# Building the normalised-feature operands of the cosine product with ScalarE copies and SBUF-to-SBUF DMAs instead of matmuls with `twice`

A Trainium2 kernel in raw Bass, reviewed for correctness before it was run.

## The reference

~~~python
import numpy as np
import jax
import jax.numpy as jnp
def _softmax(x, axis=-1):
    return jax.nn.softmax(x, axis=axis)
def _gelu(x):
    return jax.nn.gelu(x, approximate=True)
def _silu(x):
    return jax.nn.silu(x)
def _sigmoid(x):
    return jax.nn.sigmoid(x)
def _layernorm(x, axis=-1, eps=1e-5):
    m = jnp.mean(x, axis=axis, keepdims=True)
    v = jnp.var(x, axis=axis, keepdims=True)
    return (x - m) / jnp.sqrt(v + eps)
def _scatter_add(tgt, idx, src, axis=0):
    return tgt.at[idx].add(src)
def _segment_sum(src, seg, n):
    return jax.ops.segment_sum(src, seg, n)
kernel_name = 'mk_adj_resnorm_d4_adj_64_3a7f29'
def setup_inputs(seed: int = 0):
    np.random.seed(seed)
    _w = jnp.asarray
    def _rec_inputs():
        import jax
        import jax.numpy as jnp
        _gk = jax.random.key(seed)
        x = -0.000929 + 1 * jax.random.normal(jax.random.fold_in(_gk, 1), (3327, 64), jnp.float32)
        _a = jax.random.bernoulli(jax.random.fold_in(_gk, 2), 0.00240457, (3327, 3327))
        _a = jnp.logical_or(_a, jnp.swapaxes(_a, -1, -2))
        _a = jnp.logical_or(_a, jnp.eye(3327, dtype=bool))
        _af = _a.astype(jnp.float32)
        _af = _af * jax.random.uniform(jax.random.fold_in(_gk, 3), (3327, 3327), jnp.float32, 0.05, 1)
        adj = _af
        return x, adj
    x, adj = _rec_inputs()
    def _L0_gnn_setup():
        import jax, jax.numpy as jnp
        import numpy as np
        HOP = 2
        N = 16384
        HIDDEN = 64
        key = jax.random.key(seed)
        k1, k2, k3 = jax.random.split(key, 3)
        user_embs = jax.random.normal(k1, (N, HIDDEN), dtype=jnp.float32)
        adj = jax.random.uniform(k2, (N, N), dtype=jnp.float32)
        limit = float(np.sqrt(6.0 / (2 * HIDDEN + HIDDEN)))
        W = jax.random.uniform(k3, (HOP, 2 * HIDDEN, HIDDEN), dtype=jnp.float32, minval=-limit, maxval=limit)
        return {'user_embs': user_embs, 'adj': adj, 'W': W}
    _L0_gnn_all = _L0_gnn_setup()
    _L0_gnn_in = {k: v for k, v in _L0_gnn_all.items() if k in ('W', )}
    del _L0_gnn_all
    def _L1_gnn_setup():
        import jax, jax.numpy as jnp
        import numpy as np
        N = 10000
        DIM = 64
        F_CONST = 1.0
        B_CONST = 0.1
        R_CONST = 0.01
        key = jax.random.key(seed)
        k1, k2 = jax.random.split(key)
        t = jnp.zeros((1,), dtype=jnp.float32)
        x = jax.random.uniform(k1, (N, DIM), dtype=jnp.float32)
        A = jax.random.uniform(k2, (N, N), dtype=jnp.float32)
        return {'t': t, 'x': x, 'A': A}
    _L1_gnn_all = _L1_gnn_setup()
    _L1_gnn_in = {k: v for k, v in _L1_gnn_all.items() if k in ('t', )}
    del _L1_gnn_all
    def _L2_gnn_setup():
        import jax, jax.numpy as jnp
        import numpy as np
        N, D_IN, D_OUT = (8192, 64, 64)
        MAX_NEIGH = 100
        DECAY = 0.5
        key = jax.random.key(seed)
        k1, k2, k3, k4 = jax.random.split(key, 4)
        stdv = 1.0 / np.sqrt(D_OUT)
        inputs = {'input': jax.random.normal(k1, (N, D_IN), dtype=jnp.float32), 'adj': jax.random.randint(k2, (N, N), 0, 2).astype(jnp.float32), 'weight': jax.random.uniform(k3, (D_IN, D_OUT), minval=-stdv, maxval=stdv, dtype=jnp.float32), 'bias': jax.random.uniform(k4, (D_OUT,), minval=-stdv, maxval=stdv, dtype=jnp.float32)}
        return inputs
    _L2_gnn_all = _L2_gnn_setup()
    _L2_gnn_in = {k: v for k, v in _L2_gnn_all.items() if k in ('weight', 'bias', )}
    del _L2_gnn_all
    def _L3_gnn_setup():
        import jax, jax.numpy as jnp
        import numpy as np
        N = 4096
        D = 64
        NUM_LAYERS = 2
        THETA0 = 0.000244
        THETA_MAX = 0.0003
        LAM = 0.1
        TAU = 1.0
        EPS = 1e-06
        H_DENSITY = 0.005
        def _safe_norm(x, axis):
            return jnp.sqrt(jnp.maximum(jnp.sum(x * x, axis=axis), 1e-16))
        def _layer(x, H, W, Theta, Wq, bq, Wv, bv, iteration):
            scale = D ** (-0.5)
            theta_base = THETA0 + (1.0 - np.exp(-LAM * iteration)) * (THETA_MAX - THETA0)
            th_comp = theta_base
            th_edge = min(theta_base, 0.8)
            th_node = min(theta_base, 0.7)
            structural = _safe_norm(x @ W, axis=1)
            Q = x @ Wq + bq
            V = x @ Wv + bv
            edge_feat = H.T @ V
            att = Q @ edge_feat.T * scale * H
            att = jax.nn.softmax(att, axis=1)
            att_scores = att.mean(axis=0)
            importance = 0.5 * structural + 0.5 * att_scores
            comp_scores = jax.nn.softmax(importance / TAU)
            comp_mask = comp_scores >= th_comp
            x_comp = x * comp_mask[:, None]
            nrm = jnp.maximum(_safe_norm(x_comp, axis=1), 1e-08)
            xn = x_comp / nrm[:, None]
            cos = xn @ xn.T
            edge_scores = jax.nn.softmax(cos * H / TAU, axis=1)
            edge_mask = (edge_scores >= th_edge) & comp_mask[:, None]
            H_pruned = H * edge_mask
            connectivity = H_pruned.sum(axis=1)
            feat_mag = _safe_norm(x_comp, axis=1)
            node_scores = jax.nn.softmax(connectivity * feat_mag / TAU)
            connected = (H_pruned * edge_mask).sum(axis=1) > 0
            node_mask = (node_scores >= th_node) & connected
            x_final = x_comp * node_mask[:, None]
            vdeg = jnp.maximum(H_pruned.sum(axis=1), EPS)
            edeg = jnp.maximum(H_pruned.sum(axis=0), EPS)
            dv_isqrt = 1.0 / jnp.sqrt(vdeg)
            de_inv = 1.0 / edeg
            transformed = x_final @ W
            agg = H_pruned.T * dv_isqrt[None, :] @ transformed
            agg = agg * de_inv[:, None]
            msg = dv_isqrt[:, None] * (H_pruned @ agg)
            msg = msg @ Theta
            return jax.nn.relu(msg)
        key = jax.random.key(seed)
        ks = jax.random.split(key, 8)
        xav = 0.125
        X = jax.random.normal(ks[0], (N, D), jnp.float32) * 0.05
        W = jax.random.normal(ks[1], (D, D), jnp.float32) * xav
        Theta = jax.random.normal(ks[2], (D, D), jnp.float32) * xav
        Wq = jax.random.normal(ks[3], (D, D), jnp.float32) * xav
        bq = jnp.zeros((D,), jnp.float32)
        Wv = jax.random.normal(ks[4], (D, D), jnp.float32) * xav
        bv = jnp.zeros((D,), jnp.float32)
        H = (jax.random.uniform(ks[7], (N, N)) < H_DENSITY).astype(jnp.float32)
        return {'X': X, 'W': W, 'Theta': Theta, 'Wq': Wq, 'bq': bq, 'Wv': Wv, 'bv': bv, 'H': H}
    _L3_gnn_all = _L3_gnn_setup()
    _L3_gnn_in = {k: v for k, v in _L3_gnn_all.items() if k in ('W', 'Theta', 'Wq', 'bq', 'Wv', 'bv', )}
    del _L3_gnn_all
    return {
        "x": x,
        "adj": adj,
        "L0_gnn_W": _L0_gnn_in["W"],
        "L1_gnn_t": _L1_gnn_in["t"],
        "L2_gnn_weight": _L2_gnn_in["weight"],
        "L2_gnn_bias": _L2_gnn_in["bias"],
        "L3_gnn_W": _L3_gnn_in["W"],
        "L3_gnn_Theta": _L3_gnn_in["Theta"],
        "L3_gnn_Wq": _L3_gnn_in["Wq"],
        "L3_gnn_bq": _L3_gnn_in["bq"],
        "L3_gnn_Wv": _L3_gnn_in["Wv"],
        "L3_gnn_bv": _L3_gnn_in["bv"],
    }
def reference(x, adj, L0_gnn_W, L1_gnn_t, L2_gnn_weight, L2_gnn_bias, L3_gnn_W, L3_gnn_Theta, L3_gnn_Wq, L3_gnn_bq, L3_gnn_Wv, L3_gnn_bv):
    import jax
    import jax.numpy as jnp
    def _L0_gnn_ref(user_embs, adj, W):
        import jax, jax.numpy as jnp
        import numpy as np
        HOP = 2
        N = 16384
        HIDDEN = 64
        x = user_embs
        for k in range(HOP):
            agg = adj @ x
            x = jnp.tanh(jnp.concatenate([agg, x], axis=1) @ W[k])
        return x
    def _L1_gnn_ref(t, x, A):
        import jax, jax.numpy as jnp
        import numpy as np
        N = 10000
        DIM = 64
        F_CONST = 1.0
        B_CONST = 0.1
        R_CONST = 0.01
        Ax = A @ x
        outer = R_CONST * jnp.sum(x * Ax, axis=1, keepdims=True)
        return F_CONST - B_CONST * x - outer
    def _L2_gnn_ref(input, adj, weight, bias):
        import jax, jax.numpy as jnp
        import numpy as np
        N, D_IN, D_OUT = (8192, 64, 64)
        MAX_NEIGH = 100
        DECAY = 0.5
        support = input @ weight
        mask = (adj != 0).astype(support.dtype)
        rank = jnp.cumsum(mask, axis=1)
        deg = rank[:, -1:]
        k = jnp.minimum(deg, float(MAX_NEIGH))
        pos = rank - (deg - k)
        w = mask * jnp.where(pos > 0, DECAY ** (k - pos), 0.0)
        out = w @ support + bias
        return out
    def _L3_gnn_ref(X, W, Theta, Wq, bq, Wv, bv, H):
        import jax, jax.numpy as jnp
        import numpy as np
        N = 4096
        D = 64
        NUM_LAYERS = 2
        THETA0 = 0.000244
        THETA_MAX = 0.0003
        LAM = 0.1
        TAU = 1.0
        EPS = 1e-06
        H_DENSITY = 0.005
        def _safe_norm(x, axis):
            return jnp.sqrt(jnp.maximum(jnp.sum(x * x, axis=axis), 1e-16))
        def _layer(x, H, W, Theta, Wq, bq, Wv, bv, iteration):
            scale = D ** (-0.5)
            theta_base = THETA0 + (1.0 - np.exp(-LAM * iteration)) * (THETA_MAX - THETA0)
            th_comp = theta_base
            th_edge = min(theta_base, 0.8)
            th_node = min(theta_base, 0.7)
            structural = _safe_norm(x @ W, axis=1)
            Q = x @ Wq + bq
            V = x @ Wv + bv
            edge_feat = H.T @ V
            att = Q @ edge_feat.T * scale * H
            att = jax.nn.softmax(att, axis=1)
            att_scores = att.mean(axis=0)
            importance = 0.5 * structural + 0.5 * att_scores
            comp_scores = jax.nn.softmax(importance / TAU)
            comp_mask = comp_scores >= th_comp
            x_comp = x * comp_mask[:, None]
            nrm = jnp.maximum(_safe_norm(x_comp, axis=1), 1e-08)
            xn = x_comp / nrm[:, None]
            cos = xn @ xn.T
            edge_scores = jax.nn.softmax(cos * H / TAU, axis=1)
            edge_mask = (edge_scores >= th_edge) & comp_mask[:, None]
            H_pruned = H * edge_mask
            connectivity = H_pruned.sum(axis=1)
            feat_mag = _safe_norm(x_comp, axis=1)
            node_scores = jax.nn.softmax(connectivity * feat_mag / TAU)
            connected = (H_pruned * edge_mask).sum(axis=1) > 0
            node_mask = (node_scores >= th_node) & connected
            x_final = x_comp * node_mask[:, None]
            vdeg = jnp.maximum(H_pruned.sum(axis=1), EPS)
            edeg = jnp.maximum(H_pruned.sum(axis=0), EPS)
            dv_isqrt = 1.0 / jnp.sqrt(vdeg)
            de_inv = 1.0 / edeg
            transformed = x_final @ W
            agg = H_pruned.T * dv_isqrt[None, :] @ transformed
            agg = agg * de_inv[:, None]
            msg = dv_isqrt[:, None] * (H_pruned @ agg)
            msg = msg @ Theta
            return jax.nn.relu(msg)
        x = X
        for it in range(NUM_LAYERS):
            x = _layer(x, H, W, Theta, Wq, bq, Wv, bv, it)
        return x
    x = _layernorm(x + _L0_gnn_ref(x, adj, L0_gnn_W), axis=-1)
    x = _layernorm(x + _L1_gnn_ref(L1_gnn_t, x, adj), axis=-1)
    x = _layernorm(x + _L2_gnn_ref(x, adj, L2_gnn_weight, L2_gnn_bias), axis=-1)
    x = _layernorm(x + _L3_gnn_ref(x, L3_gnn_W, L3_gnn_Theta, L3_gnn_Wq, L3_gnn_bq, L3_gnn_Wv, L3_gnn_bv, adj), axis=-1)
    return x
_drawn_inputs = setup_inputs
def setup_inputs(seed=0):
    import zlib
    import numpy as np
    out = dict(_drawn_inputs(seed))
    spreads = {'L3_gnn_bq': (0.0, 0.1), 'L3_gnn_bv': (0.0, 0.1)}
    factors = {'L3_gnn_W': 8.0, 'L3_gnn_Theta': 8.0}
    for name, (base, spread) in spreads.items():
        noise = np.random.default_rng([zlib.crc32(name.encode()), seed]).standard_normal(out[name].shape)
        drawn = base * np.exp(spread * noise) if base else spread * noise
        out[name] = jnp.asarray(drawn.astype(out[name].dtype))
    for name, factor in factors.items():
        out[name] = (out[name] * factor).astype(out[name].dtype)
    return out
~~~

## The kernel before

This version passed the check below.

Parts that the change does not touch are left out, as marked.

~~~python
from contextlib import ExitStack
import concourse.bass as bass
import numpy as np
from concourse import mybir
F32 = mybir.dt.float32
BF16 = mybir.dt.bfloat16
I16 = mybir.dt.int16
I8 = mybir.dt.int8
F8 = mybir.dt.float8e4
ALU = mybir.AluOpType
ACT = mybir.ActivationFunctionType
X = mybir.AxisListType.X
RMAX = bass.bass_isa.ReduceOp.max
RADD = bass.bass_isa.ReduceOp.add
N = 3327
D = 64
P = 128
NB = (N + P - 1) // P
NP = NB * P
HALF = NP // 2
HB = NB // 2
RING = 4
EARLY_RING = 10
BANK = 512
HALF_CHUNKS = [(o, min(BANK, HALF - o)) for o in range(0, HALF, BANK)]
QUART = HALF // 2
QUART_CHUNKS = [(o, min(BANK, QUART - o)) for o in range(0, QUART, BANK)]
PIECE = HALF // 4
BY_TENSOR = 5
TAIL = 2 * BY_TENSOR
TAIL_COLS = HALF - TAIL * P
SUM_COLS = 7 * P
# ... lines 33 to 39 left out
LO, HI = slice(0, D), slice(D, P)
LN_EPS = 1e-5
HUGE = 1e30
NEIGHBOURS = 100
DECAY_SHIFT = 27
MARK = 1 << 14
THETA0, THETA_MAX, LAM = 0.000244, 0.0003, 0.1
EARLY_WEIGHTS = ["w0_agg", "w0_self", "w1_agg", "w1_self", "decay_w"]
LATE_WEIGHTS = ["hyper_w", "theta", "value_w", "query_w"]
PASSES = [("hop0", NB), ("hop1", NB), ("ode", NB), ("decay0", NB), ("decay1", NB)]
for _it in range(2):
    PASSES += [(f"{s}{_it}", NB) for s in ("edge", "att", "cos", "down", "up")]
BASE = {}
# ... lines 53 to 56 left out
EARLY = BASE["edge0"]
RESIDENT = {"hop1", "ode"}
PRODUCTS = ["att0", "cos0", "att1", "cos1"]
# ... lines 60 to 70 left out
ACT_STEPS = 10
# ... lines 72 to 82 left out
EARLY_PLACES = early_places()
LATE_SLOTS = 9
DOWN_HOMES = (4, 8, 5)
HELD = 20
HALF_HOMES = (7, 4)
HALF_RING = 2 * len(HALF_HOMES)
KEPT_BLOCKS = RING
CHUNKS = [slice(0, 4), slice(4, 8), slice(8, HB)]
PARTS = [slice(2 * c.start, 2 * c.stop) for c in CHUNKS]
CHUNK_COLS = [slice(c.start * P, c.stop * P) for c in CHUNKS]
EDGE_ORDER = [h * HB + b for c in CHUNKS for h in range(2) for b in range(HB)[c]]
EARLY_ORDER = {"hop0": EDGE_ORDER, "hop1": EDGE_ORDER[::-1], "ode": EDGE_ORDER}
PART_ORDER = {"hop0": (2, 1, 0), "hop1": (0, 1, 2), "ode": (2, 1, 0)}
EARLY_AT = {0: 7, 1: 6, 2: 4}
EARLY_LNS = 6
EDGE_CHUNK = [[EDGE_ORDER[k] % HB in range(HB)[c] for c in CHUNKS].index(True) for k in range(NB)]
KEPT_ROWS = [HB - 2, NB - 2, HB - 1, NB - 1]
OTHER_ROWS = [r for r in range(NB) if r not in KEPT_ROWS]
ROW_ORDER = {"edge": EDGE_ORDER, "att": list(range(NB)), "cos": OTHER_ROWS + KEPT_ROWS, "down": KEPT_ROWS + OTHER_ROWS,
             "up": [h * HB + b for b in range(HB) for h in range(2)]}
HOMES = {"edge": (0, 1, 2, 3, 5, 6, 7), "att": (0, 1, 2, 3), "cos": (0, 1, 2, 3), "down": range(6),
         "up": range(6)}
ADDED = NB - 3
SHARE = 288
OWN = HALF - SHARE
SHARED = NB - 2
PRUNES = NB + NB - KEPT_BLOCKS
# ... lines 110 to 132 left out
LATE_PLACES = late_places()
# ... lines 134 to 137 left out
SPLIT_LOADS = ["hop0", "edge0", "up0", "edge1", "up1"]
# ... lines 139 to 141 left out
def build_program(nc, adj, adj_t, x_nodes, early_weights, late_weights, rows, bq, consts, decay_consts, x_kept, out):
    ctx = ExitStack()
    with ctx:
        def sb(name, cols, dt):
            return ctx.enter_context(nc.sbuf_tensor(name, [P, cols], dt))
        def sem(name):
            return ctx.enter_context(nc.semaphore(name))
# ... lines 149 to 179 left out
        support3 = query.bitcast(BF16)[:, 0:NB * 3 * D]
        nbr = [pairs[:, HALF + i * QUART:HALF + (i + 1) * QUART].bitcast(BF16) for i in range(4)]
        decay = [pairs[:, HALF + (4 + i) * QUART:HALF + (5 + i) * QUART] for i in range(2)]
        tri = decay_b[:, 0:P]
        rest_tri = decay_b[:, P:2 * P]
        start_bits = decay_b[:, 2 * P:3 * P]
        late_slots = slots + [hat_left, pairs[:, HALF + 2 * BANK:HALF + 2 * BANK + NP], early_slots[5], early_slots[6],
                              shared[:, NP:2 * NP]]
        turned = [hat_right.bitcast(I16), agg_f.bitcast(I16)]
        wt = sb("wt", len(LATE_WEIGHTS) * P, F32)
        early_wt = hats[:, 0:len(EARLY_WEIGHTS) * P]
        W = {n: t[:, i * P:(i + 1) * P] for names, t in ((EARLY_WEIGHTS, early_wt), (LATE_WEIGHTS, wt))
             for i, n in enumerate(names)}
        rowt = sb("rowt", D + 2, F32)
        value_bias, query_bias, decay_bias = rowt[:, 0:D], rowt[:, D:D + 1], rowt[:, D + 1:D + 2]
        cst = sb("cst", 2 * P + 2 * NB, F32)
        ident, twice = cst[:, 0:P], cst[:, P:2 * P]
        real, not_real = cst[:, 2 * P:2 * P + NB], cst[:, 2 * P + NB:2 * P + 2 * NB]
        ident_b = sb("ident_b", P, BF16)
# ... lines 199 to 215 left out
        ps = ctx.enter_context(nc.psum_tensor("ps", [P, 8 * BANK], F32))
        def bank(b, cols=BANK, at=0):
            return ps[:, b * BANK + at:b * BANK + at + cols]
        def node_psum(first):
# ... lines 220 to 272 left out
        relu_act = sem("relu_act")
        relu_dve = sem("relu_dve")
        decay_used = sem("decay_used")
        kept = sem("kept")
        kept_read = sem("kept_read")
        proj_psum = sem("proj_psum")
        proj_read = sem("proj_read")
        agg_cols = [sem(f"agg_cols{c}") for c in range(3)]
        part_folded = sem("part_folded")
        part_centred = sem("part_centred")
        part_squared = sem("part_squared")
        part_var = sem("part_var")
        part_sd = sem("part_sd")
        part_ready = sem("part_ready")
        part_turned = sem("part_turned")
        part_xt = sem("part_xt")
        part_value = sem("part_value")
        struct_sq = sem("struct_sq")
        struct_done = sem("struct_done")
        query_f32 = sem("query_f32")
        shift_ready = sem("shift_ready")
        hat_ready = sem("hat_ready")
        hat_psum = sem("hat_psum")
        hat_copied = sem("hat_copied")
        comp_ready = sem("comp_ready")
        mask_psum = sem("mask_psum")
        right_ready = sem("right_ready")
        query_half = sem("query_half")
        piece_ready = sem("piece_ready")
        piece_read = sem("piece_read")
        negmax_ready = sem("negmax_ready")
        exp_done = sem("exp_done")
        rz_ready = sem("rz_ready")
        row_cut = sem("row_cut")
        pruned = sem("pruned")
        share_marked = sem("share_marked")
        share_pruned = sem("share_pruned")
        share_summed = sem("share_summed")
        reduction_loaded = sem("reduction_loaded")
        product_free = sem("product_free")
        tail_weighted = sem("tail_weighted")
        tail_added = sem("tail_added")
        added_psum = sem("added_psum")
        reduction_ready = sem("reduction_ready")
        colsum_psum = sem("colsum_psum")
        colsum_sbuf = sem("colsum_sbuf")
        colsum_t = sem("colsum_t")
        part_max = sem("part_max")
        all_max = sem("all_max")
# ... lines 322 to 360 left out
        def first_part_landed(eng, name):
            eng.wait_ge(first_landed, 16 * (SPLIT_LOADS.index(name) + 1))
        def landed(eng, name, k):
            slot, loaded, loads = place_of(name, k)
# ... lines 365 to 371 left out
        def _(sp):
# ... lines 373 to 393 left out
            def decay_stream(q, ks):
                for k in ks:
# ... lines 396 to 398 left out
                    dst, loaded, _ = place_of(f"decay{q}", k)
                    src = halves(adj_t[(NB - 1 - k) * P:(NB - k) * P, :])[:, :, q * QUART:(q + 1) * QUART]
                    sp.dma_start(halves(dst), src).then_inc(loaded, 16)
            def late_stream(name, source, first=0, last=NB):
                kind, it = name[:-1], int(name[-1])
                for k, row in enumerate(ROW_ORDER[kind]):
                    home, _, free = LATE_PLACES[name, k]
                    if free is None or not first <= k < last:
# ... lines 407 to 522 left out
        def _(pe):
# ... lines 524 to 570 left out
            def to_features(source, first):
# ... lines 572 to 574 left out
                return last
            def on_both_partition_halves(left, right, n):
                for o, w in QUART_CHUNKS:
                    for h in range(2):
# ... lines 579 to 651 left out
            for q in range(2):
# ... lines 653 to 667 left out
                def step(k, last_block=False, q=q, marks=marks, own_bits=own_bits):
                    dw = decay[k % 2].bitcast(BF16)
                    for c, (o, w) in enumerate(QUART_CHUNKS):
# ... lines 671 to 674 left out
                        if not last_block:
                            for s in range(2):
                                mm(bank(2 * s + c, w), rest_tri, marks(k)[:, s * QUART + o:s * QUART + o + w],
                                   start=False)
                            own_bits(k + 1, c)
                        at = place(NB - 1 - k) * 3 * D
                        for third in range(3):
                            for s in range(2):
                                last = mm(ps[s * D:(s + 1) * D, (4 + 2 * q + c) * BANK:(4 + 2 * q + c) * BANK + w],
                                          support3[:, at + third * D:at + (third + 1) * D],
                                          dw[:, s * QUART + o:s * QUART + o + w], start=False)
                    last.then_inc(decay_used, 1)
                for c in range(2):
# ... lines 688 to 690 left out
                for b in (4 + 2 * q, 5 + 2 * q):
                    mm(bank(b), zeros_b[:, :], ones_b[:, :])
                for k in range(NB):
                    if q == 0 and k > 0:
                        pe.wait_ge(support_ready, 3 - part_of_row("decay0", k))
                    step(k, last_block=k == NB - 1)
                    if q == 0 and k in (1, 5):
                        early_turn((1, 0)[k // 5])
                    elif q == 0 and k in (2, 6):
                        support_part((1, 0)[k // 5])
                    if q == 1 and k == 3:
                        fold_part(0, None, agg_cols[0], 1)
                    elif q == 1 and k == 10:
                        turn_part(0, 0, cur)
                    elif q == 1 and k == 12:
                        value_part(0, 0)
            def product(name, left, right):
                g = PRODUCTS.index(name)
                it, sums = g // 2, name.startswith("att")
                for b in (6, 7):
                    mm(bank(b), zeros_b[:, :], ones_b[:, :])
                def piece(k, c):
                    buf, ago = piece_place(name, k, c)
# ... lines 714 to 716 left out
                    pe.wait_ge(piece_read, (g * NB + k) * 4 + c + 1 - ago + 5)
                    for h, side in enumerate((LO, HI)):
                        last = mm(bank(2 * buf + h, PIECE), left[side, row * P:(row + 1) * P],
                                  right[side, c * PIECE:(c + 1) * PIECE])
                    last.then_inc(piece_ready, 1)
                def columns(k):
# ... lines 723 to 764 left out
                columns(NB - 1)
                mm(bank(5, 1), zeros_b[:, :], ones_b[:, 0:1]).then_inc(colsum_psum, 1)
                keep_running(3 if sums else 6)
            def turn_sums(it, sums):
# ... lines 769 to 772 left out
            for it in range(2):
# ... lines 774 to 780 left out
                    value_part(1, 1)
                def between(k, it=it):
                    if it == 1:
                        if k == 0:
                            value_part(1, 2)
                    elif k == 0:
                        fold_part(1, None, agg_cols[1], 1)
                        fold_part(2, None, agg_cols[1], 1)
                    elif k == 2:
                        turn_part(0, 1, cur)
                        turn_part(0, 2, cur)
                    elif k == 4:
                        value_part(0, 1)
                        value_part(0, 2)
                    if k == 9:
                        pe.wait_ge(value_ready, 3 * it + 3)
                        on_both_partition_halves(W["query_w"], xt, 0).then_inc(query_half, 1)
                    elif k == 11:
                        pe.wait_ge(query_f32, 4 * it + 2)
                        on_both_partition_halves(W["query_w"], xt, 1).then_inc(query_half, 1)
                    elif k == 13:
                        pe.wait_ge(query_f32, 4 * it + 4)
                        pe.wait_ge(hat_ready, it + 1)
                        to_features(scr_b, 4).then_inc(hat_psum, 1)
                    elif k in (15, 17):
                        n = (15, 17).index(k)
                        pe.wait_ge(hat_copied, 5 * it + 1 + 2 * n)
                        on_both_partition_halves(twice, hat_right, n).then_inc(hat_psum, 1)
                    elif k == 19:
                        pe.wait_ge(hat_copied, 5 * it + 5)
                        to_nodes(xt, W["hyper_w"], 4).then_inc(proj_psum, 1)
                for k in range(NB):
                    pe.wait_ge(value_ready, 3 * it + EDGE_CHUNK[k] + 1)
                    if k == NB - 1:
                        first_part_landed(pe, f"edge{it}")
                    else:
                        landed(pe, f"edge{it}", k)
                    gather(f"edge{it}", k, scr_a, slot_of(f"edge{it}", k))
                    between(k)
                pe.wait_ge(evac_act, it + 1)
                pe.wait_ge(evac_dve, it + 1)
                pe.wait_ge(proj_read, it + 1)
                product(f"att{it}", query, edge_right)
                turn_sums(it, True)
                keep_running(8)
                pe.wait_ge(comp_ready, 2 * it + 1)
                for b in range(HB):
                    for h in range(2):
                        marks = comp_b[:, 2 * b + h:2 * b + h + 1].to_broadcast([P, D])
                        last = mm(ps[h * D:(h + 1) * D, 2 * BANK + b * P:2 * BANK + (b + 1) * P], marks, ident_b[:, :])
                    if b in (3, HB - 1):
                        last.then_inc(mask_psum, 1)
                product(f"cos{it}", hat_left, hat_right)
                def turn(pair, it=it):
                    for g, rows_ in enumerate((range(16), range(16, NB))):
                        if pair:
                            pe.wait_ge(turned_sbuf, it * NB + 2 * (pair - 1) + g + 1)
                        for q in rows_:
                            last = pe.transpose(ps[:, 4 * BANK + q * D:4 * BANK + (q + 1) * D].bitcast(BF16),
                                                sign_pairs[:, q * HALF + pair * P:q * HALF + (pair + 1) * P],
                                                ident_b[:, :])
                        last.then_inc(turned_psum, 1)
                pe.wait_ge(down_ready, 2 * it + 1)
                for k in range(NB):
                    if k == NB - 1:
                        pe.wait_ge(edeg_read, it + 1)
                        turn(0)
                    pe.wait_ge(pruned, it * PRUNES + NB + max(0, k - KEPT_BLOCKS + 1))
                    if k == KEPT_BLOCKS:
                        pe.wait_ge(down_ready, 2 * it + 2)
                    gather(f"down{it}", k, cur, slot_of(f"down{it}", k))
                    if k == KEPT_BLOCKS - 1:
                        turn_sums(it, False)
                for c in range(4):
                    pe.wait_ge(down_evac, 4 * it + c + 1)
                    if c == 0:
                        pe.wait_ge(turned_sbuf, it * NB + 2)
# ... lines 858 to 880 left out
        def _(act):
            def early_evac(n, name, rank):
# ... lines 883 to 886 left out
                c = PART_ORDER[name][rank]
                act.activation(agg_f[:, CHUNK_COLS[c]], ps[:, CHUNK_COLS[c]], ACT.Copy).then_inc(early_cols[c], 1)
            def features(r, first=0):
                act.wait_ge(xt_psum, r + 1)
                act.activation(xt[:, 0:2 * BANK], bank(first, 2 * BANK), ACT.Copy).then_inc(xt_act, 1)
            def root(dst, src, ready, n, done, bias=0.0):
                act.wait_ge(ready, n)
                act.activation(dst, src, ACT.Sqrt, bias=bias).then_inc(done, 1)
            def evac_part(c, source, n_done):
                act.wait_ge(block_done, EARLY_RING + n_done)
                act.activation(agg_f[:, CHUNK_COLS[c]], source[:, CHUNK_COLS[c]], ACT.Copy).then_inc(agg_cols[c], 1)
            def square_part(n, c):
                act.wait_ge(part_centred, n + 1)
# ... lines 900 to 904 left out
            def xt_part(it, c):
                act.wait_ge(part_turned, 3 * it + c + 1)
                cols = CHUNK_COLS[c]
                act.activation(xt[:, cols], ps[:, 4 * BANK + cols.start:4 * BANK + cols.stop], ACT.Copy)\
                    .then_inc(part_xt, 1)
            def early_tanh(n, rank, c, dst, done):
                act.wait_ge(folded, 3 * n + rank + 1)
                act.activation(of_part(dst, c), blocks3(early_psum(c)), ACT.Tanh).then_inc(done, 1)
            def early_xt(c):
                act.wait_ge(xt_psum, 2 + 3 - c)
                act.activation(xt[:, CHUNK_COLS[c]], early_psum(c), ACT.Copy).then_inc(xt_act, 1)
            act.wait_ge(consts_made, 5)
            features(0, first=4)
            early_evac(0, "hop0", 0)
            early_evac(0, "hop0", 2)
            for rank, c in enumerate((2, 1, 0)):
                early_tanh(0, rank, c, cur[:, :], x_ready)
            features(1, first=4)
# ... lines 923 to 938 left out
            for q in range(2):
                for k in range(NB):
                    act.wait_ge(decay_used, q * NB + k + 3)
                    for c, (o, w) in enumerate(QUART_CHUNKS):
                        act.wait_ge(tri_done, 4 * (q * NB + k) + 2 * c + 1)
                        dst = decay[k % 2].bitcast(I16)[:, o:o + w]
                        act.activation(dst, bank(c, w), ACT.Relu).then_inc(relu_act, 1)
                        if q * NB + k < ACT_STEPS:
                            act.wait_ge(tri_done, 4 * (q * NB + k) + 2 * c + 2)
                            dst = decay[k % 2].bitcast(I16)[:, QUART + o:QUART + o + w]
                            act.activation(dst, bank(2 + c, w), ACT.Relu).then_inc(relu_act, 1)
                    if q == 0 and k == 0:
                        square_part(4, 1)
                        root_part(4, 1)
                    elif q == 0 and k == 2:
                        early_xt(1)
                        square_part(5, 0)
                    elif q == 0 and k == 4:
                        root_part(5, 0)
                    elif q == 0 and k == 6:
                        early_xt(0)
                    elif q == 1 and k == 1:
                        act.wait_ge(decay_used, 4 + NB)
                        act.activation(agg_f[:, 0:QUART], bank(4, QUART), ACT.Identity, bias=decay_bias)\
                            .then_inc(agg_cols[0], 1)
                    elif q == 1 and k == 5:
                        square_part(EARLY_LNS, 0)
                    elif q == 1 and k == 7:
                        root_part(EARLY_LNS, 0)
                    elif q == 1 and k == 11:
                        xt_part(0, 0)
            square_part(EARLY_LNS + 1, 1)
            square_part(EARLY_LNS + 2, 2)
            root_part(EARLY_LNS + 1, 1)
            root_part(EARLY_LNS + 2, 2)
            for it in range(2):
                for c in range(0 if it else 1, 3):
                    xt_part(it, c)
                act.wait_ge(shift_ready, it + 1)
                for n in range(2):
                    act.wait_ge(query_half, 2 * it + n + 1)
                    for h in range(2):
                        act.activation(query[:, h * HALF + n * QUART:h * HALF + (n + 1) * QUART], bank(4 + 2 * h, QUART),
                                       ACT.Identity, bias=tiny["query_shift"][:, :], scale=D ** -0.5)\
                            .then_inc(query_f32, 1)
                root(small["norm"][:, :], small["rnorm"][:, :], norm_sq, it + 1, norm_rt)
                act.wait_ge(hat_psum, 3 * it + 1)
                act.activation(hat_right, bank(4, HALF), ACT.Copy).then_inc(hat_copied, 1)
                for n in range(2):
                    act.wait_ge(hat_psum, 3 * it + n + 2)
                    for h in range(2):
                        act.activation(hat_left[:, h * HALF + n * QUART:h * HALF + (n + 1) * QUART],
                                       bank(4 + 2 * h, QUART), ACT.Copy).then_inc(hat_copied, 1)
                root(small["structural"][:, :], small["imp"][:, :], struct_sq, it + 1, struct_done)
                act.wait_ge(block_done, EARLY_RING + BASE[f"att{it}"])
                act.activation(edge_right[:, 0:2 * BANK], ps[:, 0:2 * BANK], ACT.Copy).then_inc(evac_act, 1)
                def exps(name, k):
                    bufs = products_of(name)
                    act.wait_ge(negmax_ready, PRODUCTS.index(name) * NB + k + 1)
                    b = k % len(bufs)
                    act.activation(bufs[b][:, 0:N], bufs[b][:, 0:N], ACT.Exp, bias=negmax[:, b:b + 1],
                                   accum_out=rowsum[:, b:b + 1]).then_inc(exp_done, 1)
                for k in range(NB):
                    exps(f"att{it}", k)
                def node_exp(r):
                    act.wait_ge(soft_bias, r + 1)
                    act.activation(small["node_e"][:, :], small["node_z"][:, :], ACT.Exp, bias=tiny["ngmax"][:, :],
                                   accum_out=tiny["psum_"][:, :]).then_inc(part_sum, 1)
                act.wait_ge(colsum_psum, 2 * it + 1)
                act.activation(col_rows[:, 0:BANK], bank(6), ACT.Copy).then_inc(colsum_sbuf, 1)
                node_exp(2 * it)
                def sign(k):
                    act.wait_ge(row_cut, it * NB + k + 1)
                    row = ROW_ORDER["cos"][k]
                    act.activation(interleaved(sign_marks[:, row * NP:(row + 1) * NP]), halves(prod[k % 2][:, 0:NP]),
                                   ACT.Sign, bias=cut[:, k % 2:k % 2 + 1], scale=-1.0, saturate=False)                        .then_inc(product_free, 1)
                act.wait_ge(right_ready, 2 * it + 2)
                def sum_share(k):
                    at = place(ROW_ORDER["cos"][k])
                    act.wait_ge(share_pruned, it * SHARED + k + 1)
                    if it * SHARED + k:
                        act.wait_ge(share_summed, it * SHARED + k)
                    act.activation(halves(share_sink[:, :]), halves(slot_of(f"cos{it}", k)[:, :])[:, :, OWN:HALF], ACT.Copy,
                                   accum_out=small["conn_share"][:, at:at + 1]).then_inc(share_summed, 1)
                for k in range(NB):
# ... lines 1024 to 1029 left out
                act.wait_ge(colsum_psum, 2 * it + 2)
                act.activation(col_rows, ps[:, 6 * BANK:6 * BANK + SUM_COLS], ACT.Copy).then_inc(colsum_sbuf, 1)
                act.activation(tiny["unused_root"][:, :], eps_t[:, :], ACT.Sqrt).then_inc(root_loaded, 1)
                def copy_turned(pair):
                    for g, cols in enumerate((slice(0, 16 * P), slice(16 * P, NP))):
                        act.wait_ge(turned_psum, it * NB + 2 * pair + g + 1)
                        if pair == 1:
                            act.wait_ge(agg_psum, 4 * it + 4)
                        elif pair:
                            act.wait_ge(up_pruned, it * NB + 2 * (pair - 1))
                        act.activation(turned[pair % 2][:, cols],
                                       ps[:, 4 * BANK:4 * BANK + HALF].bitcast(I16)[:, cols], ACT.Copy)\
                            .then_inc(turned_sbuf, 1)
                copy_turned(0)
                act.wait_ge(block_done, EARLY_RING + BASE[f"up{it}"])
                for c, (o, w) in enumerate(HALF_CHUNKS):
                    act.activation(agg_f[:, o:o + w], ps[:, o:o + w], ACT.Copy).then_inc(down_evac, 1)
                for pair in range(1, HB):
                    copy_turned(pair)
# ... lines 1049 to 1077 left out
        def _(dve):
# ... lines 1079 to 1087 left out
            def features(r, first=0):
                dve.wait_ge(xt_psum, r + 1)
                dve.tensor_copy(xt[:, 2 * BANK:HALF], bank(first, HALF - 2 * BANK, 2 * BANK)).then_inc(xt_dve, 1)
            def centre_part(c):
                mean = small["mean"][:, :]
# ... lines 1093 to 1192 left out
            for q in range(2):
# ... lines 1194 to 1196 left out
                for k in range(NB):
                    for c, (o, w) in enumerate(QUART_CHUNKS if q * NB + k >= ACT_STEPS else ()):
                        if c == 0:
                            dve.wait_ge(decay_used, q * NB + k + 3)
                        dve.wait_ge(tri_done, 4 * (q * NB + k) + 2 * c + 2)
                        dst = decay[k % 2].bitcast(I16)[:, QUART + o:QUART + o + w]
                        dve.tensor_scalar(dst, bank(2 + c, w), 0.0, None, ALU.max).then_inc(relu_dve, 1)
                    if k + 2 < NB:
                        mask_of(k + 2, q)
                    if q == 0 and k == 0:
                        var_part(4, 1)
                        ready_part(4, 1)
                    elif q == 0 and k == 1:
                        drift_product(0)
                        drift_part(0)
                    elif q == 0 and k == 3:
                        split_part(1)
                    elif q == 0 and k == 4:
                        var_part(5, 0)
                        ready_part(5, 0)
                    elif q == 0 and k == 7:
                        split_part(0)
                    elif q == 1 and k == 4:
                        decayed_part(0)
                    elif q == 1 and k == 6:
                        var_part(EARLY_LNS + 0, 0)
                    elif q == 1 and k == 8:
                        new_x_part(0)
                    elif q == 1 and k == 14:
                        value_part(0, 0)
            dve.wait_ge(decay_used, 4 + 2 * NB)
            dve.tensor_scalar(agg_f[:, QUART:HALF], bank(6, QUART), decay_bias, None, ALU.add).then_inc(agg_cols[1], 1)
            decayed_part(1)
            decayed_part(2)
# ... lines 1231 to 1234 left out
            def product_piece(name, k, c):
                g, bufs = PRODUCTS.index(name), products_of(name)
                if c == 0:
                    landed(dve, name, k)
                    if name.startswith("cos"):
                        dve.wait_ge(product_free, g * NB + k + 1)
                        if k >= 2:
                            dve.wait_ge(share_marked, g // 2 * SHARED + min(k - 1, SHARED))
                    elif k >= 3:
                        dve.wait_ge(product_free, g * NB + k - 2 + 2)
                        dve.wait_ge(tail_weighted, g // 2 * ADDED + min(k - 2, ADDED))
# ... lines 1246 to 1251 left out
            def product_max(name, k):
                g = PRODUCTS.index(name)
                dve.wait_ge(piece_read, (g * NB + k) * 4 + 4 + 5)
                b = k % len(products_of(name))
# ... lines 1256 to 1293 left out
                dve.tensor_scalar(tiny["ngmax"][:, :], tiny["gmax"][:, :], -1.0, None, ALU.mult).then_inc(soft_bias, 1)
                if meanwhile is not None:
                    meanwhile()
                dve.wait_ge(all_sum, r + 1)
            def above(dst, threshold):
                return dve.tensor_scalar(dst, small["node_e"][:, :], 1.0 / threshold, tiny["gsum"][:, :], ALU.mult,
                                         ALU.is_ge)
            for it in range(2):
                th_comp, th_edge, th_node = thresholds(it)
                S = {n: t[:, :] for n, t in small.items()}
                dve.tensor_scalar(tiny["query_shift"][:, :], query_bias, D ** -0.5, None, ALU.mult).then_inc(shift_ready, 1)
                for c in range(0 if it else 1, 3):
                    value_part(it, c)
                link(dve.tensor_tensor(scr_b, cur[:, :], cur[:, :], ALU.mult))
                link(dve.tensor_reduce(S["rnorm"], blocks3(scr_b), axis=X, op=ALU.add))
                dve.tensor_scalar(S["rnorm"], S["rnorm"], 1e-16, None, ALU.max).then_inc(norm_sq, 1)
                dve.wait_ge(norm_rt, it + 1)
                link(dve.tensor_scalar(S["rnorm"], S["norm"], 1e-8, None, ALU.max))
                link(dve.reciprocal(S["rnorm"], S["rnorm"]))
                dve.tensor_tensor(blocks3(scr_b), blocks3(cur[:, :]), per_node(S["rnorm"]), ALU.mult)\
                    .then_inc(hat_ready, 1)
                dve.wait_ge(proj_psum, it + 1)
                dve.tensor_copy(blocks3(xw[:, :]), node_psum(4)).then_inc(proj_read, 1)
                dve.wait_ge(proj_read, it + 1)
                dve.wait_ge(hat_psum, 3 * it + 1)
                link(dve.tensor_tensor(scr_b, xw[:, :], xw[:, :], ALU.mult))
                link(dve.tensor_reduce(S["imp"], blocks3(scr_b), axis=X, op=ALU.add))
                dve.tensor_scalar(S["imp"], S["imp"], 1e-16, None, ALU.max).then_inc(struct_sq, 1)
                dve.wait_ge(struct_done, it + 1)
                link(dve.scalar_tensor_tensor(out=S["imp"], in0=S["structural"], scalar=0.5, in1=real, op0=ALU.mult,
                                              op1=ALU.mult))
                link(dve.tensor_tensor(S["imp"], S["imp"], not_real, ALU.add))
                dve.wait_ge(block_done, EARLY_RING + BASE[f"att{it}"])
                dve.tensor_copy(edge_right[:, 2 * BANK:HALF], ps[:, 2 * BANK:HALF]).then_inc(evac_dve, 1)
                def weigh(k):
                    dve.wait_ge(exp_done, 2 * it * NB + k + 1)
                    weight = dve.reciprocal(row_rz[:, k % 3:k % 3 + 1], rowsum[:, k % 3:k % 3 + 1])
                    if k == NB - 1:
                        link(weight)
                        weight = dve.tensor_tensor(row_rz[:, k % 3:k % 3 + 1], row_rz[:, k % 3:k % 3 + 1],
                                                   real[:, k:k + 1], ALU.mult)
                    weight.then_inc(rz_ready, 1)
                attention_pass(f"att{it}", weigh)
                dve.wait_ge(colsum_psum, 2 * it + 1)
                dve.tensor_copy(col_rows[:, BANK:SUM_COLS], bank(7, SUM_COLS - BANK)).then_inc(colsum_sbuf, 1)
                dve.wait_ge(added_psum, it + 1)
                link(dve.scalar_tensor_tensor(out=S["node_z"][:, 2 * TAIL:NB], in0=added_sums, scalar=0.5 / N,
                                              in1=S["imp"][:, 2 * TAIL:NB], op0=ALU.mult, op1=ALU.add))
                link(dve.tensor_copy(S["node_z"][:, 0:2 * TAIL], S["imp"][:, 0:2 * TAIL]))
# ... lines 1343 to 1349 left out
                dve.tensor_scalar(S["blocked"], S["comp"], -HUGE, HUGE, ALU.mult, ALU.add).then_inc(comp_ready, 1)
                for n, cols in enumerate((slice(0, BANK), slice(BANK, HALF))):
                    dve.wait_ge(mask_psum, 2 * it + n + 1)
                    masked = dve.tensor_tensor(hat_right[:, cols], ps[:, 2 * BANK + cols.start:2 * BANK + cols.stop],
                                               hat_right[:, cols], ALU.mult)
                    if n == 0:
                        masked.then_inc(right_ready, 1)
                link(masked)
                dve.tensor_copy(hat_right[HI, HALF - 1:HALF], hat_right[HI, HALF - 2:HALF - 1]).then_inc(right_ready, 1)
                if it == 0:
                    dve.wait_ge(kept_read, 1)
# ... lines 1361 to 1498 left out
def kernel(x, adj, L0_gnn_W, L1_gnn_t, L2_gnn_weight, L2_gnn_bias, L3_gnn_W, L3_gnn_Theta, L3_gnn_Wq, L3_gnn_bq,
# ... lines 1500 to 1520 left out
    late = np.concatenate([twice_diagonal(m) for m in (f(L3_gnn_W), f(L3_gnn_Theta), f(L3_gnn_Wv))]
                          + [np.tile(f(L3_gnn_Wq), (2, 2))], 1)
# ... lines 1523 to 1525 left out
    twice = np.tile(np.eye(D, dtype=np.float32), (2, 2))
# ... lines 1527 to 1536 left out
    args = [nc.dram_tensor(n, a.shape, F32, kind="ExternalInput").ap() for n, a in arrays.items()]
    kept = nc.dram_tensor("x_kept", (P, NB * D), F32, kind="Internal").ap()
    out = nc.dram_tensor("out", (P, NB, D), F32, kind="ExternalOutput").ap()
# ... lines 1540 to 1545 left out
~~~

## The change

The cosine product needs `hat_left` to hold every node's normalised features on both partition halves. The earlier code produced it with two rounds of matmuls by the doubled identity, each followed by ScalarE evacuation. Now ScalarE copies each partition half of the feature PSUM straight into its own side of `hat_left`, and two DMAs on the ScalarE queue move `hat_right` across to the opposite side. This takes PE work and PSUM traffic out of the edge pass, and the transfers hide behind the attention product.

~~~diff
--- before.py
+++ after.py
@@ -293,8 +293,9 @@
         shift_ready = sem("shift_ready")
         hat_ready = sem("hat_ready")
         hat_psum = sem("hat_psum")
         hat_copied = sem("hat_copied")
+        hat_moved = sem("hat_moved")
         comp_ready = sem("comp_ready")
         mask_psum = sem("mask_psum")
         right_ready = sem("right_ready")
         query_half = sem("query_half")
@@ -801,14 +802,10 @@
                     elif k == 13:
                         pe.wait_ge(query_f32, 4 * it + 4)
                         pe.wait_ge(hat_ready, it + 1)
                         to_features(scr_b, 4).then_inc(hat_psum, 1)
-                    elif k in (15, 17):
-                        n = (15, 17).index(k)
-                        pe.wait_ge(hat_copied, 5 * it + 1 + 2 * n)
-                        on_both_partition_halves(twice, hat_right, n).then_inc(hat_psum, 1)
                     elif k == 19:
-                        pe.wait_ge(hat_copied, 5 * it + 5)
+                        pe.wait_ge(hat_copied, 3 * it + 3)
                         to_nodes(xt, W["hyper_w"], 4).then_inc(proj_psum, 1)
                 for k in range(NB):
                     pe.wait_ge(value_ready, 3 * it + EDGE_CHUNK[k] + 1)
                     if k == NB - 1:
@@ -829,8 +826,10 @@
                         marks = comp_b[:, 2 * b + h:2 * b + h + 1].to_broadcast([P, D])
                         last = mm(ps[h * D:(h + 1) * D, 2 * BANK + b * P:2 * BANK + (b + 1) * P], marks, ident_b[:, :])
                     if b in (3, HB - 1):
                         last.then_inc(mask_psum, 1)
+                pe.wait_ge(hat_copied, 3 * it + 3)
+                pe.wait_ge(hat_moved, 32 * (it + 1))
                 product(f"cos{it}", hat_left, hat_right)
                 def turn(pair, it=it):
                     for g, rows_ in enumerate((range(16), range(16, NB))):
                         if pair:
@@ -981,15 +980,16 @@
                         act.activation(query[:, h * HALF + n * QUART:h * HALF + (n + 1) * QUART], bank(4 + 2 * h, QUART),
                                        ACT.Identity, bias=tiny["query_shift"][:, :], scale=D ** -0.5)\
                             .then_inc(query_f32, 1)
                 root(small["norm"][:, :], small["rnorm"][:, :], norm_sq, it + 1, norm_rt)
-                act.wait_ge(hat_psum, 3 * it + 1)
+                act.wait_ge(hat_psum, it + 1)
                 act.activation(hat_right, bank(4, HALF), ACT.Copy).then_inc(hat_copied, 1)
-                for n in range(2):
-                    act.wait_ge(hat_psum, 3 * it + n + 2)
-                    for h in range(2):
-                        act.activation(hat_left[:, h * HALF + n * QUART:h * HALF + (n + 1) * QUART],
-                                       bank(4 + 2 * h, QUART), ACT.Copy).then_inc(hat_copied, 1)
+                for h, side in enumerate((LO, HI)):
+                    act.activation(hat_left[side, h * HALF:(h + 1) * HALF], bank(4, HALF)[side, :], ACT.Copy)\
+                        .then_inc(hat_copied, 1)
+                act.wait_ge(hat_copied, 3 * it + 1)
+                for h, side, other in ((0, LO, HI), (1, HI, LO)):
+                    act.dma_start(hat_left[other, h * HALF:(h + 1) * HALF], hat_right[side, :]).then_inc(hat_moved, 16)
                 root(small["structural"][:, :], small["imp"][:, :], struct_sq, it + 1, struct_done)
                 act.wait_ge(block_done, EARLY_RING + BASE[f"att{it}"])
                 act.activation(edge_right[:, 0:2 * BANK], ps[:, 0:2 * BANK], ACT.Copy).then_inc(evac_act, 1)
                 def exps(name, k):
@@ -1314,9 +1314,9 @@
                     .then_inc(hat_ready, 1)
                 dve.wait_ge(proj_psum, it + 1)
                 dve.tensor_copy(blocks3(xw[:, :]), node_psum(4)).then_inc(proj_read, 1)
                 dve.wait_ge(proj_read, it + 1)
-                dve.wait_ge(hat_psum, 3 * it + 1)
+                dve.wait_ge(hat_psum, it + 1)
                 link(dve.tensor_tensor(scr_b, xw[:, :], xw[:, :], ALU.mult))
                 link(dve.tensor_reduce(S["imp"], blocks3(scr_b), axis=X, op=ALU.add))
                 dve.tensor_scalar(S["imp"], S["imp"], 1e-16, None, ALU.max).then_inc(struct_sq, 1)
                 dve.wait_ge(struct_done, it + 1)
~~~

## The check

The check is the build for the chip, then a run in the instruction-level simulator with its race detector on. The run must end, and the outputs must be finite and agree with the reference within bounds. The ways it can end:

A. it passes
B. a data race: two accesses to the same memory (SBUF, PSUM or DRAM) that nothing orders, a PSUM bank conflict among them
C. a semaphore race: a wait that different increments can meet, or an increment or clear that is not ordered with a wait and can change what the wait sees
D. deadlock or hang: instructions wait on each other for ever, whether the build finds the cycle, the simulator stops, or the run times out
E. NaN or inf turns up in an output or on the way
F. wrong values: finite, but they differ from the reference by more than the check allows
G. a read of memory that was never written or still holds another tile's data, or an access out of bounds
H. the build refuses the kernel: no space, an operand or instruction that the hardware rules do not allow, or a check of the builder such as low-precision accumulation
I. the chip stops the program with an error

## The review, before the run

Sizes: N = 3327, so NB = 26, NP = 3328, HALF = 1664 and QUART = 832. `hat_right` holds half 0 of the nodes on LO and half 1 on HI. `hat_left` must hold all NP columns on both sides.

**Layout.** The ScalarE copies fill `hat_left[LO, 0:HALF]` and `hat_left[HI, HALF:NP]`. The DMAs fill `hat_left[HI, 0:HALF]` from `hat_right[LO]` and `hat_left[LO, HALF:NP]` from `hat_right[HI]`. The four rectangles are disjoint and cover everything. They hold the same values the `twice` matmuls gave, so no read is uninitialised and numerics are unaffected.

**`hat_psum`.** It now gets one increment per iteration. ScalarE and VectorE both wait for `it + 1`. Safe.

**`hat_copied`.** It gets three increments per iteration, all from ScalarE in order. The waits are `3 * it + 1` before the DMAs and `3 * it + 3` on PE. Safe.

**`hat_moved`.** It gets 2 x 16 per iteration, and PE waits for `32 * (it + 1)`, which needs both DMAs in full. The second iteration's DMAs follow a `hat_psum` increment that PE makes after its first `hat_moved` wait, so the iterations cannot mix.

**PSUM banks 4 to 7.** At k = 19, PE waits for `hat_copied` to reach `3 * it + 3` before `to_nodes(xt, W["hyper_w"], 4)` writes there. All three ScalarE reads are done by then. Safe.

**Writes to `hat_left`.** Home 4 is used by `down` and `up`, not by `edge`, `att` or `cos`. The earlier PE readers come before PE's `hat_psum` increment at k = 13, and ScalarE waits on that before copying or issuing. The DMA reads `hat_right` only after `act.wait_ge(hat_copied, 3 * it + 1)`, so read-after-write holds.

**Reads of `hat_left`.** `product(f"cos{it}", ...)` comes after PE's two new waits. Safe.

**Rewriting `hat_right` deserves the least trust.** The DMAs read `hat_right[side, :]` asynchronously, and only `hat_moved` reports their end. Later VectorE masks the same buffer in place with `dve.tensor_tensor(hat_right[:, cols], ps[...], hat_right[:, cols], ALU.mult)`. It also overwrites the last column with `dve.tensor_copy(hat_right[HI, HALF - 1:HALF], ...)`.

Before the change, the second readers of `hat_right` were PE matmuls at k = 15 and 17. PE then produced the masks, so `dve.wait_ge(mask_psum, 2 * it + n + 1)` ordered those reads ahead of the overwrite. With a DMA as reader, that chain must pass through `hat_moved`.

`hat_moved` is new, so the diff shows every use of it: the definition, the two ScalarE DMA increments and one PE wait. On PE the order is `pe.wait_ge(comp_ready, 2 * it + 1)`, the mask matmuls with `last.then_inc(mask_psum, 1)`, and only then `pe.wait_ge(hat_moved, 32 * (it + 1))`. Both `mask_psum` increments can therefore happen with `hat_moved` still at 0.

The other routes to VectorE do not help. `proj_psum` depends on `hat_copied`, which counts ScalarE copies only. `exp_done` and `colsum_sbuf` show that ScalarE went on after issuing the DMAs, not that they finished. As the Trainium skill's DMA page states, the completion semaphore is the ordering available. Nothing joins it to VectorE before the write.

In time, the whole attention product separates the two accesses, so the values would almost certainly be right. A detector that follows ordering edges still sees an unordered DMA read and VectorE write on `hat_right`, already in the first iteration. Placing the `hat_moved` wait before the mask matmuls, or adding one on VectorE, would close it.

**Remaining checks.** Partition slices start at 0 and 64, and the DMAs are plain same-size SBUF copies. One more semaphore is unlikely to exceed the budget. There is no wait cycle, because the DMAs depend only on ScalarE's first copy.

Chances: A 0.11, B 0.80, C 0.02, D 0.01, E 0.01, F 0.02, G 0.01, H 0.02, I 0.00.

Forecast: B

## The result

The version failed with a data race.

~~~text
RaceCondition: Single-core race (core 0)
WRITE(shared) without proper synchronization with prior op READ(shared) that updates hat_moved to 16, but this WRITE only waited on hat_moved >= 0. The prior op is SDMA packets on HWDGE queue of Activation (qActDynamicHW) engines 0,1,2,3,4,5,6,7,8,9,10,11,12,13,14,15 (#0 on engine 0).
Prior Instruction I-9395 : ACT DMACopy wait:S[hat_copied]>=1 out=[dt.float32@shared_set+745472:[[11648, 64], [1, 1664]]] in=[dt.float32@shared_set+3328:[[11648, 64], [1, 1664]]] queue=qActDynamicHW mode=Copy oob_is_err=True cce_op=AluOpType.bypass single_packet=False ant_dge_precooked=False  update:S[hat_moved]+=16
Current Instruction I-11123 : DVE TensorTensor wait:S[mask_psum]>=1 out=[dt.float32@shared_set+3328:[[11648, 128], [1, 512]]] in=[dt.float32@ps_set+1024:[[4096, 128], [1, 512]], dt.float32@shared_set+3328:[[11648, 128], [1, 512]]] op=AluOpType.mult  update:S[right_ready]++1
~~~

## The repair

A later version passed the same check. Against the failing version:

~~~diff
--- before.py
+++ after.py
@@ -1342,18 +1342,19 @@
                 link(dve.tensor_copy(S["node_z"][:, 0:2 * TAIL], S["imp"][:, 0:2 * TAIL]))
                 def score(sums, of):
                     return dve.scalar_tensor_tensor(out=of(S["node_z"]), in0=sums, scalar=0.5 / N, in1=of(S["node_z"]),
                                                     op0=ALU.mult, op1=ALU.add)
                 link(on_column_sums(2 * it, score))
                 node_softmax(2 * it)
                 above(comp_b[:, :], th_comp).then_inc(comp_ready, 1)
                 link(above(S["comp"], th_comp))
                 dve.tensor_scalar(S["blocked"], S["comp"], -HUGE, HUGE, ALU.mult, ALU.add).then_inc(comp_ready, 1)
+                dve.wait_ge(hat_moved, 32 * (it + 1))
                 for n, cols in enumerate((slice(0, BANK), slice(BANK, HALF))):
                     dve.wait_ge(mask_psum, 2 * it + n + 1)
                     masked = dve.tensor_tensor(hat_right[:, cols], ps[:, 2 * BANK + cols.start:2 * BANK + cols.stop],
                                                hat_right[:, cols], ALU.mult)
                     if n == 0:
                         masked.then_inc(right_ready, 1)
                 link(masked)
                 dve.tensor_copy(hat_right[HI, HALF - 1:HALF], hat_right[HI, HALF - 2:HALF - 1]).then_inc(right_ready, 1)
                 if it == 0:
~~~

## Why

The change gave `hat_right` a new kind of reader and did not tell its later writer about it. The new reader is `act.dma_start(hat_left[other, h * HALF:(h + 1) * HALF], hat_right[side, :]).then_inc(hat_moved, 16)`. The later writer is VectorE: `dve.tensor_tensor(hat_right[:, cols], ...)`, which masks `hat_right` in place, and the `dve.tensor_copy(hat_right[HI, HALF - 1:HALF], ...)` after it.

The message can be matched to the code by its numbers. The earlier instruction waits for `hat_copied` >= 1, which is `3 * it + 1` with `it` = 0. Its output offset is 745472 = 64 * 11648, so it starts at partition 64, column 0, over 64 partitions and 1664 columns. That is `hat_left[HI, 0:HALF]`, so this is the DMA with `h` = 0. Its input starts at partition 0, column 3328, which is `hat_right[LO, :]`.

The later instruction waits for `mask_psum` >= 1, which is `2 * it + n + 1` with `it` = 0 and `n` = 0. It writes 128 partitions by 512 columns from the same column 3328, and reads PSUM at column 1024 = 2 * BANK. That is the first masking multiply of the first iteration. Its output covers the rows and the first 512 columns that the DMA reads.

The DMA is issued by ScalarE but reads on its own. Its end is shown only by `hat_moved`. In the failing version the only wait on that semaphore is `pe.wait_ge(hat_moved, 32 * (it + 1))`. In PE's code it stands after the mask matmuls that end in `last.then_inc(mask_psum, 1)`. VectorE can therefore be released by `mask_psum` before PE has looked at `hat_moved`. No other path carries it: the name is new, so no line left out above can wait on it. This is why the tool says the write "only waited on hat_moved >= 0".

Before the change the second readers of `hat_right` were PE matmuls with `twice`. They came before the mask matmuls in PE's own order, so `mask_psum` covered them. Moving the read to a DMA broke that chain without touching the masking lines.

The repair adds one line before the masking loop: `dve.wait_ge(hat_moved, 32 * (it + 1))`. Two DMAs add 16 each per iteration, so 32 in the first and 64 in the second mean that both have completed. VectorE takes the wait before both multiplies and the last-column copy, so one line covers all three writes and both DMAs. This is a real cure: the writer now waits for its asynchronous readers. The rest of the printed repair is unchanged context.

PE's wait on `hat_moved` stays, and it serves the other hazard, the product's read of what the DMAs write into `hat_left`. Moving that wait above the mask matmuls should also order VectorE through `mask_psum`; not run.

The tool reported only the first conflict. The second DMA reads `hat_right[HI, :]`, which the same multiply rewrites, so by the code it was unordered too; no separate report shows it.

## On a chip

On a chip the order is equally unenforced: the skill's DMA page gives the completion semaphore as the ordering a kernel author has, and an overtaken DMA would put masked values into `hat_left`. Harm is unlikely in practice, because the write follows 26 attention exponentials of 3327 elements, about 72 µs by the ScalarE page's per-element rate, while each DMA moves about 426 KB, a few µs by the DMA page's fit, which was measured for SWDGE. This rests on those pages and the code; no chip run is shown.

## The review in hindsight

The review forecast the right letter and named the right pair of accesses. The deciding step was to ask who rewrites the DMA's source, where a look at the destination alone would have stopped at PE's new waits. It then put PE's lines in order: "the mask matmuls with `last.then_inc(mask_psum, 1)`, and only then `pe.wait_ge(hat_moved, 32 * (it + 1))`". It also saw that a semaphore new in the diff cannot be waited on in unprinted lines, which closed the question. One of its two suggested repairs, a wait on VectorE, is the one that was made.

## What to carry to other kernels

When a copy moves from a compute engine to a DMA, check the source buffer as well as the destination: whoever next overwrites the source must be ordered after the DMA's read of it, here by a wait for the DMA's full completion count. A wait on the consumer's engine protects other engines only if it stands before the increment that releases them. Look again at write-after-read chains that ran through the removed instructions, because the writer's own lines may not appear in the diff.
